# A change to a kernel

A Trainium2 kernel in raw Bass. Each change is traced through the code before it is run; then its result is given, and at the end why.

## The inputs

The reference program's inputs, by name, type and shape:

~~~text
x: float32 [8, 256, 128]
ctx_1024: float32 [8, 256, 128]
mask_BxS2_bf1: bool [8, 256]
L0_xattn_w_q: float32 [128, 128]
L0_xattn_w_k: float32 [128, 128]
L0_xattn_w_v: float32 [128, 128]
L0_xattn_w_o: float32 [128, 128]
L0_ffn_w_gate: int32 [384, 128]
L0_ffn_w_up: int32 [384, 128]
L0_ffn_w_down: int32 [128, 384]
~~~

## The kernel

This version passes the check below. Parts that the changes do not touch are left out, as marked.

~~~python
from contextlib import ExitStack
import concourse.bass as bass
from concourse import mybir
F32 = mybir.dt.float32
BF16 = mybir.dt.bfloat16
I32 = mybir.dt.int32
U8 = mybir.dt.uint8
ALU = mybir.AluOpType
ACT = mybir.ActivationFunctionType
AX = mybir.AxisListType
P = 128
HEADS = 16
DK = 8
PARTS = 3
PRODUCTS = 6
Q_GROUPS = ((2, 1, 3), (1, 4, 2), (0, 1, 1))
K_GROUPS = ((0, 1, 3), (3, 2, 2), (4, 1, 1))
SPREAD = DK * PRODUCTS
MASK_ROW = SPREAD
SHIFT_ROW = MASK_ROW + 1
MAX_ROWS = MASK_ROW + 1
ROWS = SHIFT_ROW + 2
HALF_ROWS = 64
RING = 16
LANES = 4
QUADS = HEADS // LANES
VCOLS = 32
V_RING = 4
WEIGHT_SCALE = 1.0 / 127.0
EPS = 1e-5
ONES_PAIR = 1.0 + 0x3F80 / 2.0**23
def build(nc, x, ctxT, mask, wkq_in, wvo_in, wff_in, out):
    _, B, TT, D = x.shape
    S = TT * P
    HALF = HEADS // 2
    CH = 3
    LAST = B - 1
    SCALE = float(DK) ** -0.5
    with ExitStack() as ctx:
        def sb(name, shape, dt):
            return ctx.enter_context(nc.sbuf_tensor(name, shape, dt))
        def bank(name):
            return ctx.enter_context(nc.psum_tensor(name, [P, 512], F32))
        def sem(name):
            return ctx.enter_context(nc.semaphore(name))
        score_bank = [bank(f"score_bank{i}") for i in range(2)]
        max_bank = [bank(f"max_bank{i}") for i in range(2)]
        pv_bank, post_bank, ffn_bank, prep_bank = (bank(f"{n}_bank") for n in ("pv", "post", "ffn", "prep"))
        k_rows = [nc.dram_tensor(f"k_rows{b}", [SPREAD, HEADS * S], BF16, kind="Internal") for b in range(B)]
        q_rows = [nc.dram_tensor(f"q_rows{b}", [SPREAD, HEADS * S], BF16, kind="Internal") for b in range(B)]
        ident = sb("ident", [P, P], F32)
        ident_bf = sb("ident_bf", [P, P], BF16)
        minus_half = sb("minus_half", [P, B * TT], F32)
        wkq = sb("wkq", [P, 2, D], F32)
        wvo = sb("wvo", [P, 2, D], F32)
        wff_int = sb("wff_int", [P, CH * 3, P], I32)
        wff = sb("wff", [P, CH * 3, P], F32)
        mask_u8 = sb("mask_u8", [B, S], U8)
        mask_f = sb("mask_f", [B, S], F32)
        mask_bias = sb("mask_bias", [B, S], BF16)
        x_all = sb("x_all", [P, B, TT, D], F32)
        ctx_all = sb("ctx_all", [P, B, S], F32)
        x1 = sb("x1", [P, B, TT, D], F32)
        y = sb("y", [P, B, TT, D], F32)
        q_ops = [sb(f"q_ops{i}", [P, HEADS, S], BF16) for i in range(2)]
        k_ops = [sb(f"k_ops{i}", [P, HEADS, S], BF16) for i in range(2)]
        v_ops = [sb(f"v_ops{i}", [P, TT, HEADS // 2, 2, VCOLS], F32) for i in range(V_RING)]
        kq_f = sb("kq_f", [P, 2 * S], F32)
        kq_rest = sb("kq_rest", [P, 2 * S], F32)
# ... lines 70 to 75 left out
        xn1_t = sb("xn1_t", [P, S], F32)
# ... lines 77 to 82 left out
        neg_max = sb("neg_max", [P, 2, TT, HEADS], F32)
# ... lines 84 to 94 left out
        ctx_in = [sem(f"ctx_in{i}") for i in range(4)]
        wkq_loaded, wvo_loaded, wff_loaded, mask_loaded = (sem(f"{w}_loaded") for w in ("wkq", "wvo", "wff", "mask"))
        k_bounced = [sem(f"k_bounced{b}") for b in range(B)]
        q_bounced = [sem(f"q_bounced{b}") for b in range(B)]
        k_spread = [sem(f"k_spread{b}") for b in range(B)]
        q_spread = [sem(f"q_spread{b}") for b in range(B)]
        shift_spread = [[sem(f"shift_spread{b}_{g}") for g in range(2)] for b in range(B)]
        stored = sem("stored")
        ident_zero, ident_ready, consts_ready = sem("ident_zero"), sem("ident_ready"), sem("consts_ready")
        q_filled, k_filled = [sem(f"q_filled{i}") for i in range(2)], [sem(f"k_filled{i}") for i in range(2)]
        v_zero, v_filled = sem("v_zero"), sem("v_filled")
        mask_sub, mask_ready = sem("mask_sub"), sem("mask_ready")
        table_loaded, wff_ready = sem("table_loaded"), sem("wff_ready")
        k_proj, q_proj, kq_proj, v_proj = sem("k_proj"), sem("q_proj"), sem("kq_proj"), sem("v_proj")
        xn1_turned, xn2_turned = sem("xn1_turned"), sem("xn2_turned")
        scores_ready, max_scores_ready = sem("scores_ready"), sem("max_scores_ready")
# ... lines 111 to 114 left out
        k_part1, k_part2, q_part1, q_part2 = (sem(n) for n in ("k_part1", "k_part2", "q_part1", "q_part2"))
        kq_copied = sem("kq_copied")
        xn1_t_ready, xn2_t_ready, attn_t_ready = sem("xn1_t_ready"), sem("xn2_t_ready"), sem("attn_t_ready")
        v_ready, max_t_ready, tanh_ready = sem("v_ready"), sem("max_t_ready"), sem("tanh_ready")
        max_done = sem("max_done")
        stats1_done, moments1_done, var1_done = sem("stats1_done"), sem("moments1_done"), sem("var1_done")
        stats2_done, moments2_done, var2_done = sem("stats2_done"), sem("moments2_done"), sem("var2_done")
        k_rest, k0_part3, q_rest, q0_part3 = (sem(n) for n in ("k_rest", "k0_part3", "q_rest", "q0_part3"))
        recip_done, attn_done, x1_done = sem("recip_done"), sem("attn_done"), sem("x1_done")
        gated_done, hidden_done, y_done = sem("gated_done"), sem("hidden_done"), sem("y_done")
        rstd1_done, xn1_done, rstd2_done, xn2_done = (sem(n) for n in ("rstd1_done", "xn1_done", "rstd2_done",
                                                                       "xn2_done"))
        part1_done, rest_done, part2_done, part3_done = (sem(n) for n in ("part1_done", "rest_done", "part2_done",
                                                                          "part3_done"))
        k1_part3, q1_part3 = sem("k1_part3"), sem("q1_part3")
        max_part1, max_part2 = sem("max_part1"), sem("max_part2")
        block = ctx.enter_context(nc.Block())
        def rows(ops, b, n):
            first = HALF_ROWS * (b % 2)
            return ops[(b // 2) % 2][first:first + n]
        def x_wait(eng, b):
            eng.wait_ge(x_in[min(b, 2)], 16)
        def ctx_wait(eng, b):
            eng.wait_ge(ctx_in[(0, 1, 2, 2, 3, 3, 3, 3)[b]], 16)
        def from_dram(eng, b, side):
            dram, ops, wrote, landed = ((q_rows, q_ops, q_bounced, q_spread), (k_rows, k_ops, k_bounced, k_spread))[side]
            eng.wait_ge(wrote[b], 16 * PARTS)
            if b >= 4:
                eng.wait_ge(scores_ready, HEADS * (b - 3))
            eng.dma_start(rows(ops, b, SPREAD).rearrange("r h s -> r (h s)"), dram[b].ap()).then_inc(landed[b], 16)
        def spread_mask(eng, b):
            first = HALF_ROWS * (b % 2) + MASK_ROW
            eng.dma_start(k_ops[(b // 2) % 2][first:first + 1],
                          mask_bias[b:b + 1, :].rearrange("o (n s) -> o n s", n=1).broadcast_to([1, HEADS, S]))\
                .then_inc(k_spread[b], 16)
        @block.sync
        def _(sp):
            def to_dram(b, side, part):
                dram, groups, landed = ((q_rows, Q_GROUPS, q_bounced), (k_rows, K_GROUPS, k_bounced))[side]
                first, stride, n = groups[part]
                of = kq_parts[:, b % 2, part, S * (1 - side):S * (2 - side)]
                to = dram[b].ap()
                row = HEADS * S
                sp.dma_start(bass.AP(to.tensor, first * DK * row, [(S, P), (stride * DK * row, n), (1, S)]),
                             bass.AP(of.tensor, of.offset, [of.ap[0], (0, n), of.ap[1]])).then_inc(landed[b], 16)
            def spread_shift(b, g):
                first = HALF_ROWS * (b % 2) + SHIFT_ROW
                sp.wait_ge(max_t_ready, 2 * b + g + 1)
                sp.dma_start(q_ops[(b // 2) % 2][first:first + 2, HALF * g:HALF * (g + 1)], max_t[g][:, :])\
                    .then_inc(shift_spread[b][g], 16)
            def store(b):
                sp.wait_ge(y_done, b + 1)
                sp.dma_start(out[:, b], y[:, b]).then_inc(stored, 16)
            sp.dma_start(ctx_all[:, 0], ctxT[:, 0]).then_inc(ctx_in[0], 16)
            sp.dma_start(x_all[:, 0], x[:, 0]).then_inc(x_in[0], 16)
            sp.dma_start(x_all[:, 1], x[:, 1]).then_inc(x_in[1], 16)
            sp.dma_start(ctx_all[:, 1], ctxT[:, 1]).then_inc(ctx_in[1], 16)
            sp.dma_start(x_all[:, 2:B], x[:, 2:B]).then_inc(x_in[2], 16)
            for part, done in enumerate((k_part1, k_part2, k0_part3)):
                sp.wait_ge(done, 1)
                to_dram(0, 1, part)
            for part, done in enumerate((q_part1, q_part2, q0_part3)):
                sp.wait_ge(done, 1)
                to_dram(0, 0, part)
            sp.wait_ge(q_filled[0], 1)
            from_dram(sp, 0, 0)
            sp.dma_start(ctx_all[:, 2:4], ctxT[:, 2:4]).then_inc(ctx_in[2], 16)
            for part, done in enumerate((k_part1, k_part2, k1_part3)):
                sp.wait_ge(done, 1 if part == 2 else 2)
                to_dram(1, 1, part)
            for part, done in enumerate((q_part1, q_part2, q1_part3)):
                sp.wait_ge(done, 1 if part == 2 else 2)
                to_dram(1, 0, part)
            sp.wait_ge(k_filled[0], 1)
            from_dram(sp, 1, 1)
            spread_mask(sp, 1)
            from_dram(sp, 1, 0)
            sp.dma_start(wff_int[:, :, :], wff_in).then_inc(wff_loaded, 16)
            spread_shift(0, 0)
            sp.dma_start(ctx_all[:, 4:B], ctxT[:, 4:B]).then_inc(ctx_in[3], 16)
            for b in range(B):
                spread_shift(b, 1)
                if b + 2 < B:
                    for side in (1, 0):
                        for part, done in enumerate((part1_done, part2_done, part3_done)):
# ... lines 200 to 203 left out
                if b + 2 < B:
                    if b == 0:
                        sp.wait_ge(k_filled[1], 1)
                        sp.wait_ge(q_filled[1], 1)
                    from_dram(sp, b + 2, 1)
                    spread_mask(sp, b + 2)
# ... lines 210 to 214 left out
            sp.wait_ge(stored, 16 * B)
        @block.tensor
        def _(pe):
            def scores(b, k, t):
                n = HEADS * b + k
                if t == 0:
                    if k % HALF == 0:
                        pe.wait_ge(shift_spread[b][k // HALF], 16)
                    if n >= 2:
                        pe.wait_ge(probs_ready, n - 1)
                mm = pe.matmul(score_bank[k % 2][:, t * S:(t + 1) * S], rows(k_ops, b, ROWS)[:, k, t * P:(t + 1) * P],
                               rows(q_ops, b, ROWS)[:, k, :], start=True, stop=True)
                if t == TT - 1:
                    mm.then_inc(scores_ready, 1)
            def max_scores(b, k, t):
                n = HEADS * b + k
                if t == 0:
                    if k == 0:
                        pe.wait_ge(k_spread[b], 32)
                        pe.wait_ge(q_spread[b], 16)
                    if n >= 2:
                        pe.wait_ge(max_done, n - 1)
                mm = pe.matmul(max_bank[k % 2][:, t * S:(t + 1) * S],
                               rows(q_ops, b, MAX_ROWS)[:, k, t * P:(t + 1) * P],
                               rows(k_ops, b, MAX_ROWS)[:, k, :], start=True, stop=True)
                if t == TT - 1:
                    mm.then_inc(max_scores_ready, 1)
            def turn_xn1(b, to):
                pe.wait_ge(xn1_done, b + 1)
                for t in range(TT):
                    mm = pe.transpose(to[:, t * P:(t + 1) * P], xn1[:, t], ident[:, :])
                mm.then_inc(xn1_turned, 1)
            def project_k(b, to):
                ctx_wait(pe, b)
                return pe.matmul(to, wkq[:, 0], ctx_all[:, b], start=True, stop=True)
            def project_q(b, to):
                pe.wait_ge(xn1_t_ready, b + 1)
                return pe.matmul(to, wkq[:, 1], xn1_t[:, :], start=True, stop=True)
            def project_v(b, to):
                for t in range(TT):
                    mm = pe.matmul(to[:, t * P:(t + 1) * P], ctx_all[:, b, t * P:(t + 1) * P], wvo[:, 0],
                                   start=True, stop=True)
                mm.then_inc(v_proj, 1)
            def turn_max(b, g, to):
                pe.wait_ge(max_part2, 2 * b + g + 1)
                turned = to[:, :].bitcast(BF16)
                for t in range(TT):
                    mm = pe.transpose(turned[0:2 * HALF, t * P:(t + 1) * P],
                                      max_parts[:, g, t].rearrange("p i h -> p (i h)"), ident_bf[:, :])
                mm.then_inc(max_turned, 1)
            def times_v(b, quad):
                pe.wait_ge(probs_ready, HEADS * b + LANES * (quad + 1))
# ... lines 267 to 302 left out
            def turn_xn2(b):
                pe.wait_ge(xn2_done, b + 1)
                for t in range(TT):
                    mm = pe.transpose(post_bank[:, t * P:(t + 1) * P], xn2[:, t], ident[:, :])
                mm.then_inc(xn2_turned, 1)
            def project_gate(b, c, to):
                pe.wait_ge(xn2_t_ready, b + 1)
                pe.matmul(to[:, 0:S], wff[:, 2 * c], xn2_t[:, :], start=True, stop=True)
            def project_up(b, c, to):
                pe.matmul(to[:, S:2 * S], wff[:, 2 * c + 1], xn2_t[:, :], start=True, stop=True).then_inc(gate_up, 1)
            def project_gate_up(b, c, to):
                project_gate(b, c, to)
                project_up(b, c, to)
            def project_down(b, t, to):
                pe.wait_ge(hidden_done, CH * (b + 1))
                for c in range(CH):
                    mm = pe.matmul(to[:, t * P:(t + 1) * P], hidden[:, c, t * P:(t + 1) * P], wff[:, 2 * CH + c],
                                   start=c == 0, stop=c == CH - 1)
                if t == TT - 1:
                    mm.then_inc(down_done, 1)
            def both(b, k):
                for n in (k, k + 1):
                    for t in range(TT):
                        scores(b, n, t)
                        if b < LAST:
                            max_scores(b + 1, n, t)
            def keep_warm(n, to):
                for _ in range(n):
                    pe.matmul(to[:, 0:P], ident_bf[:, :], ident_bf[:, :], start=True, stop=True)
            def max_head(b, k):
                for t in range(TT):
                    max_scores(b, k, t)
            pe.wait_ge(ident_ready, 2)
            keep_warm(18, pv_bank)
            pe.wait_ge(wkq_loaded, 16)
            project_k(0, score_bank[0][:, 0:S]).then_inc(k_proj, 1)
            project_k(1, max_bank[0][:, 0:S]).then_inc(k_proj, 1)
            keep_warm(16, pv_bank)
            turn_xn1(0, score_bank[1])
            keep_warm(6, pv_bank)
            project_q(0, ffn_bank[:, 0:S]).then_inc(q_proj, 1)
            pe.wait_ge(wvo_loaded, 16)
            project_v(0, post_bank)
            turn_xn1(1, prep_bank)
            keep_warm(6, pv_bank)
            project_q(1, score_bank[1][:, 0:S]).then_inc(q_proj, 1)
            pe.wait_ge(v_ready, 1)
            project_v(1, post_bank)
            keep_warm(40, pv_bank)
            pe.wait_ge(k_rest, 2)
            for k in range(HEADS):
                max_head(0, k)
                keep_warm(4, pv_bank)
                if k == 8:
                    turn_xn1(2, prep_bank)
                if k == 10:
                    pe.wait_ge(v_ready, 2)
                    turn_max(0, 0, post_bank)
                if k == 12:
                    pe.wait_ge(xn1_t_ready, 3)
                    project_k(2, prep_bank[:, 0:S])
                    project_q(2, prep_bank[:, S:2 * S]).then_inc(kq_proj, 1)
            pe.wait_ge(q_rest, 2)
            for b in range(LAST):
                prep = b + 3 < B
                both(b, 0)
                if b >= 2:
                    turn_xn2(b - 2)
                if b == 0:
                    pe.wait_ge(kq_copied, 1)
                elif b + 2 < B:
                    pe.wait_ge(v_ready, b + 3)
                else:
                    pe.wait_ge(max_t_ready, 2 * b + 1)
                turn_max(b, 1, prep_bank)
                if b >= 1:
                    times_v(b - 1, 3)
# ... lines 380 to 390 left out
                if b == 0:
                    pe.wait_ge(v_ready, 3)
                    turn_xn1(3, prep_bank)
                if b >= 1:
# ... lines 395 to 482 left out
        def _(act):
            def exp(b, k):
                n = HEADS * b + k
                if k % LANES == 0 and n >= RING:
                    act.wait_ge(pv_done, n // LANES - RING // LANES + 1)
                act.wait_ge(scores_ready, n + 1)
                act.activation(probs[:, k % RING].rearrange("p t s -> p (t s)"), score_bank[k % 2][:, :], ACT.Exp,
                               scale=SCALE).then_inc(probs_ready, 1)
            def copy_max_t(b, g, of):
                act.wait_ge(max_turned, 2 * b + g + 1)
                if b:
                    act.wait_ge(shift_spread[b - 1][g], 16)
                act.activation(max_t[g][:, :], of[:, :].bitcast(BF16)[0:2 * HALF, 0:S], ACT.Copy)\
                    .then_inc(max_t_ready, 1)
# ... lines 497 to 502 left out
            def copy_attn_t(b):
                act.wait_ge(attn_turned, b + 1)
                if b:
                    act.wait_ge(attn_proj, b)
                act.activation(attn_t[:, :], post_bank[:, 0:S], ACT.Copy).then_inc(attn_t_ready, 1)
            def copy_xn1_t(b, of):
                act.wait_ge(xn1_turned, b + 1)
                if b:
                    if b <= 2:
                        act.wait_ge(q_proj, b)
                    else:
                        act.wait_ge(kq_proj, b - 2)
                act.activation(xn1_t[:, :], of[:, 0:S], ACT.Copy).then_inc(xn1_t_ready, 1)
            def copy_xn2_t(b):
                act.wait_ge(xn2_turned, b + 1)
                if b:
                    act.wait_ge(gate_up, CH * b)
                act.activation(xn2_t[:, :], post_bank[:, 0:S], ACT.Copy).then_inc(xn2_t_ready, 1)
            def copy_kq(b):
                act.wait_ge(kq_proj, b - 1)
                if b > 2:
                    act.wait_ge(rest_done, b - 2)
                act.activation(kq_f[:, :], prep_bank[:, :], ACT.Copy).then_inc(kq_copied, 1)
            def part1(b, part, proj, of, lo, done):
                act.wait_ge(proj, b + 1)
                act.activation(kq_parts[:, b, part, lo:lo + S], of, ACT.Copy).then_inc(done, 1)
            def place_v(b, of):
                act.wait_ge(v_proj, b + 1)
                if b < V_RING:
                    act.wait_ge(v_filled, b + 1)
                else:
                    act.wait_ge(pv_done, QUADS * (b - V_RING + 1))
                to = v_ops[b % V_RING][:, :, :, :, :]
                act.activation(bass.AP(to.tensor, to.offset, [to.ap[0], (2 * VCOLS, TT * HEADS // 2), (VCOLS + DK, 2),
                                                              (1, DK)]),
                               of[:, 0:TT * D].rearrange("p (n s d) -> p n s d", s=2, d=DK), ACT.Copy)\
                    .then_inc(v_ready, 1)
            def gate_tanh(b, c, of):
                n = CH * b + c
                act.wait_ge(gate_up, n + 1)
                if n >= 2:
                    act.wait_ge(gated_done, n - 1)
                act.activation(tanh[:, n % 2], of[:, 0:S], ACT.Tanh, scale=0.5 * WEIGHT_SCALE).then_inc(tanh_ready, 1)
            act.dma_start(wkq[:, :, :], wkq_in).then_inc(wkq_loaded, 16)
            act.dma_start(wvo[:, :, :], wvo_in).then_inc(wvo_loaded, 16)
            act.dma_start(mask_u8[:, :], mask).then_inc(mask_loaded, 16)
            act.wait_ge(ident_ready, 1)
            act.activation(tanh[:, 0, 0:1], ident[:, 0:1], ACT.Exp).then_inc(table_loaded, 1)
            act.activation(k_ops[1][:, :, :].rearrange("p h s -> p (h s)").bitcast(F32),
                           ident[:, 0:1].broadcast_to([P, HEADS * S // 2]), ACT.Copy, bias=ONES_PAIR, scale=0.0)\
                .then_inc(k_filled[1], 1)
            part1(0, 0, k_proj, score_bank[0][:, 0:S], 0, k_part1)
            part1(0, 1, k_rest, kq_rest[:, 0:S], 0, k_part2)
            part1(1, 0, k_proj, max_bank[0][:, 0:S], 0, k_part1)
            copy_xn1_t(0, score_bank[1])
            part1(0, 0, q_proj, ffn_bank[:, 0:S], S, q_part1)
            part1(1, 1, k_rest, kq_f[:, 0:S], 0, k_part2)
            part1(0, 1, q_rest, kq_rest[:, S:2 * S], S, q_part2)
            act.wait_ge(mask_ready, 1)
            act.wait_ge(k_filled[0], 1)
            spread_mask(act, 0)
            from_dram(act, 0, 1)
            place_v(0, post_bank)
            copy_xn1_t(1, prep_bank)
            part1(1, 0, q_proj, score_bank[1][:, 0:S], S, q_part1)
            part1(1, 1, q_rest, kq_f[:, S:2 * S], S, q_part2)
            place_v(1, post_bank)
            copy_xn1_t(2, prep_bank)
            copy_max_t(0, 0, post_bank)
            copy_kq(2)
            act.wait_ge(wff_loaded, 16)
            act.activation(wff[:, :, :], wff_int[:, :, :], ACT.Copy).then_inc(wff_ready, 1)
            for b in range(LAST):
                exp(b, 0)
                exp(b, 1)
                if b >= 2:
# ... lines 579 to 589 left out
                    copy_xn1_t(b + 3, prep_bank)
                if b >= 2:
                    gate_tanh(b - 2, 0, ffn_bank)
                exp(b, 6)
                exp(b, 7)
                if b + 3 < B:
                    copy_kq(b + 3)
                if b >= 1:
                    copy_attn_t(b - 1)
                exp(b, 8)
                exp(b, 9)
                copy_max_t(b + 1, 0, prep_bank)
                exp(b, 10)
# ... lines 603 to 643 left out
            gate_tanh(b, 1, score_bank[1])
            gate_tanh(b, 2, max_bank[1])
        @block.vector
        def _(dve):
            def head_max(b, k):
                dve.wait_ge(max_scores_ready, HEADS * b + k + 1)
                dve.tensor_reduce(neg_max[:, b % 2, :, k], max_bank[k % 2][:, :].rearrange("p (t s) -> p t s", t=TT),
                                  AX.X, ALU.max, negate=True).then_inc(max_done, 1)
            def parts_of_max(b, g):
                of = neg_max[:, b % 2, :, HALF * g:HALF * (g + 1)]
                dve.wait_ge(max_done, HEADS * b + HALF * (g + 1))
                dve.tensor_copy(max_parts[:, g, :, 0], of).then_inc(max_part1, 1)
                dve.wait_ge(max_part1, 2 * b + g + 1)
                dve.tensor_tensor(max_parts[:, g, :, 1], of, max_parts[:, g, :, 0], ALU.subtract)\
                    .then_inc(max_part2, 1)
            def stats_of_x(b):
                x_wait(dve, b)
                for t in range(TT):
                    ins = dve.bn_stats(stats1[:, b, t], x_all[:, b, t])
                ins.then_inc(stats1_done, 1)
            def moments_of_x(b):
                dve.wait_ge(stats1_done, b + 1)
                for t in range(TT):
                    ins = dve.bn_aggr(moments1[:, b, t], stats1[:, b, t])
                ins.then_inc(moments1_done, 1)
            def eps_of_x(b):
                dve.wait_ge(moments1_done, b + 1)
                dve.tensor_scalar(var1[:, TT * b:TT * (b + 1)], moments1[:, b, :, 1], EPS, None, ALU.add)\
                    .then_inc(var1_done, 1)
            def normalise_x(b):
                dve.wait_ge(rstd1_done, b + 1)
                if b:
                    dve.wait_ge(xn1_turned, b)
                for t in range(TT):
                    n = TT * b + t
                    ins = dve.tensor_scalar(xn1[:, t], x_all[:, b, t], moments1[:, b, t, 0:1], rstd1[:, n:n + 1],
                                            ALU.subtract, ALU.mult)
                ins.then_inc(xn1_done, 1)
            def rest(b, part1, of, to, lo, done):
                dve.wait_ge(part1, b + 1)
                dve.tensor_tensor(to[:, lo:lo + S], of, kq_parts[:, b, 0, lo:lo + S], ALU.subtract).then_inc(done, 1)
            def part3(part2, lo, done):
                dve.wait_ge(part2, 1)
                dve.tensor_tensor(kq_parts[:, 0, 2, lo:lo + S], kq_rest[:, lo:lo + S], kq_parts[:, 0, 1, lo:lo + S],
                                  ALU.subtract).then_inc(done, 1)
            def reciprocals(b):
                dve.wait_ge(pv_turned, b + 1)
                turned = post_bank[:, :].rearrange("p (n c) -> p n c", c=VCOLS)
                dve.reciprocal(recip[:, :, :], turned[:, :, 2 * DK:2 * DK + 2]).then_inc(recip_done, 1)
# ... lines 693 to 700 left out
            def residual(b):
                dve.wait_ge(attn_proj, b + 1)
                dve.tensor_tensor(x1[:, b], post_bank[:, 0:TT * D].rearrange("p (t d) -> p t d", t=TT), x_all[:, b],
                                  ALU.add).then_inc(x1_done, 1)
            def stats_of_x1(b):
                dve.wait_ge(x1_done, b + 1)
                for t in range(TT):
                    ins = dve.bn_stats(stats2[:, t], x1[:, b, t])
                ins.then_inc(stats2_done, 1)
# ... lines 710 to 716 left out
            def eps_of_x1(b):
                dve.wait_ge(moments2_done, b + 1)
                dve.tensor_scalar(var2[:, :], moments2[:, :, 1], EPS, None, ALU.add).then_inc(var2_done, 1)
            def hide(b, c, of):
                n = CH * b + c
                dve.wait_ge(tanh_ready, n + 1)
                dve.scalar_tensor_tensor(out=gated[:, n % 2], in0=tanh[:, n % 2], scalar=1.0, in1=of[:, 0:S],
                                         op0=ALU.add, op1=ALU.mult).then_inc(gated_done, 1)
                dve.wait_ge(gated_done, n + 1)
                dve.tensor_tensor(hidden[:, c], of[:, S:2 * S], gated[:, n % 2], ALU.mult).then_inc(hidden_done, 1)
            def output(b, of):
                dve.wait_ge(down_done, b + 1)
                dve.scalar_tensor_tensor(out=y[:, b], in0=of[:, 0:TT * D].rearrange("p (t d) -> p t d", t=TT),
                                         scalar=0.5 * WEIGHT_SCALE**3, in1=x1[:, b], op0=ALU.mult, op1=ALU.add)\
                    .then_inc(y_done, 1)
            def fill_q(i):
                dve.memset(q_ops[i][:, :, :].rearrange("p h s -> p (h s)").bitcast(F32), ONES_PAIR)\
                    .then_inc(q_filled[i], 1)
            fill_q(0)
            fill_q(1)
            stats_of_x(0)
            moments_of_x(0)
            eps_of_x(0)
            rest(0, k_part1, score_bank[0][:, 0:S], kq_rest, 0, k_rest)
            part3(k_part2, 0, k0_part3)
            normalise_x(0)
            stats_of_x(1)
            moments_of_x(1)
            eps_of_x(1)
            rest(1, k_part1, max_bank[0][:, 0:S], kq_f, 0, k_rest)
            dve.wait_ge(mask_loaded, 16)
            dve.tensor_scalar(mask_f[:, :], mask_u8[:, :], -1.0, 3e38, ALU.add, ALU.mult).then_inc(mask_sub, 1)
            normalise_x(1)
            rest(0, q_part1, ffn_bank[:, 0:S], kq_rest, S, q_rest)
            dve.wait_ge(mask_sub, 1)
            dve.tensor_scalar(mask_bias[:, :], mask_f[:, :], 1e3, None, ALU.mult).then_inc(mask_ready, 1)
            part3(q_part2, S, q0_part3)
            stats_of_x(2)
            moments_of_x(2)
            eps_of_x(2)
            rest(1, q_part1, score_bank[1][:, 0:S], kq_f, S, q_rest)
            stats_of_x(3)
            moments_of_x(3)
            eps_of_x(3)
            for k in range(HEADS):
                head_max(0, k)
                if k == HALF - 1:
                    parts_of_max(0, 0)
            parts_of_max(0, 1)
            for b in range(LAST):
                head_max(b + 1, 0)
                head_max(b + 1, 1)
                if b >= 3:
                    hide(b - 3, 2, ffn_bank)
                head_max(b + 1, 2)
# ... lines 772 to 777 left out
                    reciprocals(b - 1)
                    normalise(b - 1)
                head_max(b + 1, 6)
                head_max(b + 1, 7)
                if b >= 2:
                    hide(b - 2, 0, ffn_bank)
                if b < 2:
                    for c in range(2 * b + 4, 2 * b + 6):
                        stats_of_x(c)
                        moments_of_x(c)
                        eps_of_x(c)
                head_max(b + 1, 8)
                head_max(b + 1, 9)
                if b >= 1:
# ... lines 792 to 838 left out
        def _(pool):
            def root_of_x(b):
                pool.wait_ge(var1_done, b + 1)
                pool.tensor_tensor(rstd1[:, TT * b:TT * (b + 1)], var1[:, TT * b:TT * (b + 1)],
                                   minus_half[:, TT * b:TT * (b + 1)], ALU.pow).then_inc(rstd1_done, 1)
            def normalise_x(b):
                pool.wait_ge(rstd1_done, b + 1)
                pool.wait_ge(xn1_turned, b)
                for t in range(TT):
                    n = TT * b + t
                    ins = pool.tensor_scalar(xn1[:, t], x_all[:, b, t], moments1[:, b, t, 0:1], rstd1[:, n:n + 1],
                                             ALU.subtract, ALU.mult)
                ins.then_inc(xn1_done, 1)
            def part3_of_1(part2, lo, done):
                pool.wait_ge(part2, 2)
                pool.tensor_tensor(kq_parts[:, 1, 2, lo:lo + S], kq_f[:, lo:lo + S], kq_parts[:, 1, 1, lo:lo + S],
                                   ALU.subtract).then_inc(done, 1)
            def split_kq(b):
                pool.wait_ge(kq_copied, b - 1)
                pool.wait_ge(k_bounced[b - 2], 16 * PARTS)
                pool.wait_ge(q_bounced[b - 2], 16 * PARTS)
                pool.tensor_copy(kq_parts[:, b % 2, 0], kq_f[:, :]).then_inc(part1_done, 1)
                pool.wait_ge(part1_done, b - 1)
                pool.tensor_tensor(kq_rest[:, :], kq_f[:, :], kq_parts[:, b % 2, 0], ALU.subtract)\
                    .then_inc(rest_done, 1)
                pool.wait_ge(rest_done, b - 1)
                pool.tensor_copy(kq_parts[:, b % 2, 1], kq_rest[:, :]).then_inc(part2_done, 1)
            def part3_kq(b):
                pool.wait_ge(part2_done, b - 1)
                pool.tensor_tensor(kq_parts[:, b % 2, 2], kq_rest[:, :], kq_parts[:, b % 2, 1], ALU.subtract)\
                    .then_inc(part3_done, 1)
            def parts_of_max(b, g):
                of = neg_max[:, b % 2, :, HALF * g:HALF * (g + 1)]
                pool.wait_ge(max_done, HEADS * b + HALF * (g + 1))
                pool.tensor_copy(max_parts[:, g, :, 0], of).then_inc(max_part1, 1)
                pool.wait_ge(max_part1, 2 * b + g + 1)
                pool.tensor_tensor(max_parts[:, g, :, 1], of, max_parts[:, g, :, 0], ALU.subtract)\
                    .then_inc(max_part2, 1)
            def root_of_x1(b):
                pool.wait_ge(var2_done, b + 1)
                pool.tensor_tensor(rstd2[:, :], var2[:, :], minus_half[:, 0:TT], ALU.pow).then_inc(rstd2_done, 1)
# ... lines 880 to 887 left out
            def fill_v(i):
                to = v_ops[i][:, :, :, :, :]
                pool.memset(to, 0.0).then_inc(v_zero, 1)
                pool.wait_ge(v_zero, i + 1)
                pool.memset(bass.AP(to.tensor, to.offset + 2 * DK, [to.ap[0], (2 * VCOLS, TT * HEADS // 2),
                                                                    (VCOLS + 1, 2)]), 1.0).then_inc(v_filled, 1)
            pool.memset(ident[:, :], 0.0).then_inc(ident_zero, 1)
            pool.memset(ident_bf[:, :], 0.0).then_inc(ident_zero, 1)
            pool.memset(minus_half[:, :], -0.5).then_inc(consts_ready, 1)
            pool.wait_ge(ident_zero, 2)
            for m in (ident, ident_bf):
                pool.affine_select(out=m[:, :], in_=m[:, :], compare_op=ALU.not_equal, fill=1.0, base=0,
                                   pattern=[[-1, P]], channel_multiplier=1).then_inc(ident_ready, 1)
            pool.memset(k_ops[0][:, :, :].rearrange("p h s -> p (h s)").bitcast(F32), ONES_PAIR)\
                .then_inc(k_filled[0], 1)
            pool.wait_ge(consts_ready, 1)
            root_of_x(0)
            root_of_x(1)
            part3_of_1(k_part2, 0, k1_part3)
            fill_v(0)
            part3_of_1(q_part2, S, q1_part3)
            root_of_x(2)
            normalise_x(2)
            fill_v(1)
            root_of_x(3)
            split_kq(2)
            part3_kq(2)
            fill_v(2)
            fill_v(3)
            for b in range(LAST):
                if b + 3 < B:
                    normalise_x(b + 3)
                parts_of_max(b + 1, 0)
                if b + 3 < B:
                    split_kq(b + 3)
# ... lines 923 to 932 left out
INPUTS = ("x", "ctxT", "mask", "w_kq", "w_vo", "w_ff")
def kernel(x, ctx_1024, mask_BxS2_bf1, L0_xattn_w_q, L0_xattn_w_k, L0_xattn_w_v, L0_xattn_w_o, L0_ffn_w_gate,
# ... lines 935 to 938 left out
    def by_place(w):
        w = np.asarray(w)
        return w.reshape(HEADS, DK, w.shape[1]).transpose(2, 1, 0).reshape(w.shape[1], HEADS * DK)
    def by_lane(w):
        w = np.asarray(w)
        return w.reshape(-1, 2, 2, LANES, DK).transpose(0, 1, 3, 2, 4).reshape(w.shape)
# ... lines 945 to 960 left out
    aps = [nc.dram_tensor(name, arrays[name].shape, mybir.dt.from_np(arrays[name].dtype), kind="ExternalInput").ap()
           for name in INPUTS]
    out = nc.dram_tensor("out", by_row.shape, F32, kind="ExternalOutput").ap()
# ... lines 964 to 967 left out
~~~

## The check

Each version is built for the chip and then run in the instruction-level simulator with its race detector on. The run must end, and the outputs must be finite and agree with the reference within bounds. A version can fail by a data race, a semaphore race, a deadlock, NaN or inf, wrong values, a read of memory that it has not written, or a refusal by the build. The simulator fills memory that was never written with NaN and refuses most reads of bytes that still belong to an earlier tile.

## Change 1, to the kernel above

~~~diff
--- before.py
+++ after.py
@@ -29,6 +29,8 @@
 WEIGHT_SCALE = 1.0 / 127.0
 EPS = 1e-5
 ONES_PAIR = 1.0 + 0x3F80 / 2.0**23
+GROUP = 32
+OF_GROUP = GROUP // DK
 def build(nc, x, ctxT, mask, wkq_in, wvo_in, wff_in, out):
     _, B, TT, D = x.shape
     S = TT * P
@@ -58,6 +60,14 @@
         mask_u8 = sb("mask_u8", [B, S], U8)
         mask_f = sb("mask_f", [B, S], F32)
         mask_bias = sb("mask_bias", [B, S], BF16)
+        w_heads = sb("w_heads", [P, 2, D], F32)
+        head_rows = sb("head_rows", [P, OF_GROUP], F32)
+        k_heads = sb("k_heads", [P, OF_GROUP, S], F32)
+        q_heads = sb("q_heads", [P, S], F32)
+        ones_row = sb("ones_row", [P, P], BF16)
+        mask0_u8 = sb("mask0_u8", [P, S], U8)
+        mask0_f = sb("mask0_f", [P, S], F32)
+        mask0 = sb("mask0", [P, S], BF16)
         x_all = sb("x_all", [P, B, TT, D], F32)
         ctx_all = sb("ctx_all", [P, B, S], F32)
         x1 = sb("x1", [P, B, TT, D], F32)
@@ -98,6 +108,10 @@
         q_bounced = [sem(f"q_bounced{b}") for b in range(B)]
         k_spread = [sem(f"k_spread{b}") for b in range(B)]
         q_spread = [sem(f"q_spread{b}") for b in range(B)]
+        mask0_loaded = sem("mask0_loaded")
+        head_rows_ready, k_heads_ready, q_heads_ready = sem("head_rows_ready"), sem("k_heads_ready"), sem("q_heads_ready")
+        q_heads_proj, w_heads_ready = sem("q_heads_proj"), sem("w_heads_ready")
+        ones_ready, mask0_sub, mask0_ready = sem("ones_ready"), sem("mask0_sub"), sem("mask0_ready")
         shift_spread = [[sem(f"shift_spread{b}_{g}") for g in range(2)] for b in range(B)]
         stored = sem("stored")
         ident_zero, ident_ready, consts_ready = sem("ident_zero"), sem("ident_ready"), sem("consts_ready")
@@ -128,6 +142,7 @@
                                                                           "part3_done"))
         k1_part3, q1_part3 = sem("k1_part3"), sem("q1_part3")
         max_part1, max_part2 = sem("max_part1"), sem("max_part2")
+        first_max_bank = max_bank + score_bank
         block = ctx.enter_context(nc.Block())
         def rows(ops, b, n):
             first = HALF_ROWS * (b % 2)
@@ -165,7 +180,6 @@
             def store(b):
                 sp.wait_ge(y_done, b + 1)
                 sp.dma_start(out[:, b], y[:, b]).then_inc(stored, 16)
-            sp.dma_start(ctx_all[:, 0], ctxT[:, 0]).then_inc(ctx_in[0], 16)
             sp.dma_start(x_all[:, 0], x[:, 0]).then_inc(x_in[0], 16)
             sp.dma_start(x_all[:, 1], x[:, 1]).then_inc(x_in[1], 16)
             sp.dma_start(ctx_all[:, 1], ctxT[:, 1]).then_inc(ctx_in[1], 16)
@@ -176,12 +190,11 @@
             for part, done in enumerate((q_part1, q_part2, q0_part3)):
                 sp.wait_ge(done, 1)
                 to_dram(0, 0, part)
-            sp.wait_ge(q_filled[0], 1)
-            from_dram(sp, 0, 0)
-            sp.dma_start(ctx_all[:, 2:4], ctxT[:, 2:4]).then_inc(ctx_in[2], 16)
             for part, done in enumerate((k_part1, k_part2, k1_part3)):
                 sp.wait_ge(done, 1 if part == 2 else 2)
                 to_dram(1, 1, part)
+            sp.wait_ge(q_filled[0], 1)
+            from_dram(sp, 0, 0)
             for part, done in enumerate((q_part1, q_part2, q1_part3)):
                 sp.wait_ge(done, 1 if part == 2 else 2)
                 to_dram(1, 0, part)
@@ -189,8 +202,9 @@
             from_dram(sp, 1, 1)
             spread_mask(sp, 1)
             from_dram(sp, 1, 0)
+            spread_shift(0, 0)
+            sp.dma_start(ctx_all[:, 2:4], ctxT[:, 2:4]).then_inc(ctx_in[2], 16)
             sp.dma_start(wff_int[:, :, :], wff_in).then_inc(wff_loaded, 16)
-            spread_shift(0, 0)
             sp.dma_start(ctx_all[:, 4:B], ctxT[:, 4:B]).then_inc(ctx_in[3], 16)
             for b in range(B):
                 spread_shift(b, 1)
@@ -218,6 +232,10 @@
             def scores(b, k, t):
                 n = HEADS * b + k
                 if t == 0:
+                    if n == 0:
+                        pe.wait_ge(k_spread[0], 32)
+                        pe.wait_ge(q_spread[0], 16)
+                        pe.wait_ge(max_done, HEADS)
                     if k % HALF == 0:
                         pe.wait_ge(shift_spread[b][k // HALF], 16)
                     if n >= 2:
@@ -232,8 +250,7 @@
                     if k == 0:
                         pe.wait_ge(k_spread[b], 32)
                         pe.wait_ge(q_spread[b], 16)
-                    if n >= 2:
-                        pe.wait_ge(max_done, n - 1)
+                    pe.wait_ge(max_done, n - 1)
                 mm = pe.matmul(max_bank[k % 2][:, t * S:(t + 1) * S],
                                rows(q_ops, b, MAX_ROWS)[:, k, t * P:(t + 1) * P],
                                rows(k_ops, b, MAX_ROWS)[:, k, :], start=True, stop=True)
@@ -329,40 +346,69 @@
             def keep_warm(n, to):
                 for _ in range(n):
                     pe.matmul(to[:, 0:P], ident_bf[:, :], ident_bf[:, :], start=True, stop=True)
-            def max_head(b, k):
-                for t in range(TT):
-                    max_scores(b, k, t)
+            def first_max_scores(k):
+                if k == 0:
+                    pe.wait_ge(q_heads_ready, 1)
+                    pe.wait_ge(ones_ready, 1)
+                    pe.wait_ge(mask0_ready, 1)
+                if k % 4 == 0:
+                    pe.wait_ge(k_heads_ready, k // 4 + 1)
+                if k >= 4:
+                    pe.wait_ge(max_done, k - 3)
+                r = GROUP * (k % 4)
+                to = first_max_bank[k % 4]
+                for t in range(TT):
+                    pe.matmul(to[:, t * S:(t + 1) * S], q_heads[r:r + GROUP, t * P:(t + 1) * P],
+                              k_heads[r:r + GROUP, k // 4], start=True, stop=False)
+                    mm = pe.matmul(to[:, t * S:(t + 1) * S], ones_row[r:r + 1, :], mask0[r:r + 1, :],
+                                   start=False, stop=True)
+                mm.then_inc(max_scores_ready, 1)
+            def project_for_heads(side, to, of):
+                pe.wait_ge(w_heads_ready, side + 1)
+                return pe.matmul(to, w_heads[:, side], of, start=True, stop=True)
             pe.wait_ge(ident_ready, 2)
-            keep_warm(18, pv_bank)
+            keep_warm(18, max_bank[0])
             pe.wait_ge(wkq_loaded, 16)
-            project_k(0, score_bank[0][:, 0:S]).then_inc(k_proj, 1)
-            project_k(1, max_bank[0][:, 0:S]).then_inc(k_proj, 1)
-            keep_warm(16, pv_bank)
-            turn_xn1(0, score_bank[1])
-            keep_warm(6, pv_bank)
+            ctx_wait(pe, 0)
+            project_for_heads(0, pv_bank[:, S:2 * S], ctx_all[:, 0])
+            project_k(0, pv_bank[:, 0:S]).then_inc(k_proj, 1)
+            project_k(1, prep_bank[:, 0:S]).then_inc(k_proj, 1)
+            keep_warm(8, max_bank[0])
+            turn_xn1(0, score_bank[0])
+            keep_warm(6, max_bank[0])
+            pe.wait_ge(xn1_t_ready, 1)
+            project_for_heads(1, post_bank[:, 0:S], xn1_t[:, :]).then_inc(q_heads_proj, 1)
             project_q(0, ffn_bank[:, 0:S]).then_inc(q_proj, 1)
+            keep_warm(4, max_bank[0])
+            first_max_scores(0)
+            turn_xn1(1, post_bank)
+            first_max_scores(1)
+            first_max_scores(2)
+            project_q(1, post_bank[:, 0:S]).then_inc(q_proj, 1)
+            first_max_scores(3)
+            first_max_scores(4)
+            first_max_scores(5)
             pe.wait_ge(wvo_loaded, 16)
-            project_v(0, post_bank)
-            turn_xn1(1, prep_bank)
-            keep_warm(6, pv_bank)
-            project_q(1, score_bank[1][:, 0:S]).then_inc(q_proj, 1)
-            pe.wait_ge(v_ready, 1)
-            project_v(1, post_bank)
-            keep_warm(40, pv_bank)
+            pe.wait_ge(q_rest, 1)
+            project_v(0, ffn_bank)
+            first_max_scores(6)
+            first_max_scores(7)
             pe.wait_ge(k_rest, 2)
-            for k in range(HEADS):
-                max_head(0, k)
-                keep_warm(4, pv_bank)
-                if k == 8:
-                    turn_xn1(2, prep_bank)
-                if k == 10:
-                    pe.wait_ge(v_ready, 2)
-                    turn_max(0, 0, post_bank)
-                if k == 12:
-                    pe.wait_ge(xn1_t_ready, 3)
-                    project_k(2, prep_bank[:, 0:S])
-                    project_q(2, prep_bank[:, S:2 * S]).then_inc(kq_proj, 1)
+            project_v(1, prep_bank)
+            first_max_scores(8)
+            turn_xn1(2, pv_bank)
+            first_max_scores(9)
+            first_max_scores(10)
             pe.wait_ge(q_rest, 2)
+            turn_max(0, 0, post_bank)
+            first_max_scores(11)
+            first_max_scores(12)
+            pe.wait_ge(xn1_t_ready, 3)
+            project_k(2, pv_bank[:, 0:S])
+            project_q(2, pv_bank[:, S:2 * S]).then_inc(kq_proj, 1)
+            first_max_scores(13)
+            first_max_scores(14)
+            first_max_scores(15)
             for b in range(LAST):
                 prep = b + 3 < B
                 both(b, 0)
@@ -370,6 +416,7 @@
                     turn_xn2(b - 2)
                 if b == 0:
                     pe.wait_ge(kq_copied, 1)
+                    pe.wait_ge(v_ready, 2)
                 elif b + 2 < B:
                     pe.wait_ge(v_ready, b + 3)
                 else:
@@ -518,11 +565,11 @@
                 if b:
                     act.wait_ge(gate_up, CH * b)
                 act.activation(xn2_t[:, :], post_bank[:, 0:S], ACT.Copy).then_inc(xn2_t_ready, 1)
-            def copy_kq(b):
+            def copy_kq(b, of):
                 act.wait_ge(kq_proj, b - 1)
                 if b > 2:
                     act.wait_ge(rest_done, b - 2)
-                act.activation(kq_f[:, :], prep_bank[:, :], ACT.Copy).then_inc(kq_copied, 1)
+                act.activation(kq_f[:, :], of[:, :], ACT.Copy).then_inc(kq_copied, 1)
             def part1(b, part, proj, of, lo, done):
                 act.wait_ge(proj, b + 1)
                 act.activation(kq_parts[:, b, part, lo:lo + S], of, ACT.Copy).then_inc(done, 1)
@@ -543,33 +590,45 @@
                 if n >= 2:
                     act.wait_ge(gated_done, n - 1)
                 act.activation(tanh[:, n % 2], of[:, 0:S], ACT.Tanh, scale=0.5 * WEIGHT_SCALE).then_inc(tanh_ready, 1)
+            def k_of_heads(j):
+                if j == 0:
+                    act.wait_ge(head_rows_ready, 1)
+                act.activation(k_heads[:, j], pv_bank[:, S:2 * S], ACT.Copy, scale=head_rows[:, j:j + 1])\
+                    .then_inc(k_heads_ready, 1)
             act.dma_start(wkq[:, :, :], wkq_in).then_inc(wkq_loaded, 16)
+            act.dma_start(ctx_all[:, 0], ctxT[:, 0]).then_inc(ctx_in[0], 16)
+            act.dma_start(mask0_u8[:, :], mask[0:1, :].broadcast_to([P, S])).then_inc(mask0_loaded, 16)
+            act.dma_start(mask_u8[:, :], mask).then_inc(mask_loaded, 16)
             act.dma_start(wvo[:, :, :], wvo_in).then_inc(wvo_loaded, 16)
-            act.dma_start(mask_u8[:, :], mask).then_inc(mask_loaded, 16)
             act.wait_ge(ident_ready, 1)
             act.activation(tanh[:, 0, 0:1], ident[:, 0:1], ACT.Exp).then_inc(table_loaded, 1)
-            act.activation(k_ops[1][:, :, :].rearrange("p h s -> p (h s)").bitcast(F32),
-                           ident[:, 0:1].broadcast_to([P, HEADS * S // 2]), ACT.Copy, bias=ONES_PAIR, scale=0.0)\
-                .then_inc(k_filled[1], 1)
-            part1(0, 0, k_proj, score_bank[0][:, 0:S], 0, k_part1)
+            part1(0, 0, k_proj, pv_bank[:, 0:S], 0, k_part1)
+            k_of_heads(0)
             part1(0, 1, k_rest, kq_rest[:, 0:S], 0, k_part2)
-            part1(1, 0, k_proj, max_bank[0][:, 0:S], 0, k_part1)
-            copy_xn1_t(0, score_bank[1])
+            for j in range(1, OF_GROUP):
+                k_of_heads(j)
+            part1(1, 0, k_proj, prep_bank[:, 0:S], 0, k_part1)
+            copy_xn1_t(0, score_bank[0])
+            act.wait_ge(q_heads_proj, 1)
+            act.activation(q_heads[:, :], post_bank[:, 0:S], ACT.Copy).then_inc(q_heads_ready, 1)
             part1(0, 0, q_proj, ffn_bank[:, 0:S], S, q_part1)
             part1(1, 1, k_rest, kq_f[:, 0:S], 0, k_part2)
+            copy_xn1_t(1, post_bank)
             part1(0, 1, q_rest, kq_rest[:, S:2 * S], S, q_part2)
+            part1(1, 0, q_proj, post_bank[:, 0:S], S, q_part1)
             act.wait_ge(mask_ready, 1)
             act.wait_ge(k_filled[0], 1)
             spread_mask(act, 0)
             from_dram(act, 0, 1)
-            place_v(0, post_bank)
-            copy_xn1_t(1, prep_bank)
-            part1(1, 0, q_proj, score_bank[1][:, 0:S], S, q_part1)
             part1(1, 1, q_rest, kq_f[:, S:2 * S], S, q_part2)
-            place_v(1, post_bank)
-            copy_xn1_t(2, prep_bank)
+            place_v(0, ffn_bank)
+            place_v(1, prep_bank)
+            copy_xn1_t(2, pv_bank)
             copy_max_t(0, 0, post_bank)
-            copy_kq(2)
+            copy_kq(2, pv_bank)
+            act.activation(k_ops[1][:, :, :].rearrange("p h s -> p (h s)").bitcast(F32),
+                           ident[:, 0:1].broadcast_to([P, HEADS * S // 2]), ACT.Copy, bias=ONES_PAIR, scale=0.0)\
+                .then_inc(k_filled[1], 1)
             act.wait_ge(wff_loaded, 16)
             act.activation(wff[:, :, :], wff_int[:, :, :], ACT.Copy).then_inc(wff_ready, 1)
             for b in range(LAST):
@@ -593,7 +652,7 @@
                 exp(b, 6)
                 exp(b, 7)
                 if b + 3 < B:
-                    copy_kq(b + 3)
+                    copy_kq(b + 3, prep_bank)
                 if b >= 1:
                     copy_attn_t(b - 1)
                 exp(b, 8)
@@ -647,7 +706,8 @@
         def _(dve):
             def head_max(b, k):
                 dve.wait_ge(max_scores_ready, HEADS * b + k + 1)
-                dve.tensor_reduce(neg_max[:, b % 2, :, k], max_bank[k % 2][:, :].rearrange("p (t s) -> p t s", t=TT),
+                bank = max_bank[k % 2] if b else first_max_bank[k % 4]
+                dve.tensor_reduce(neg_max[:, b % 2, :, k], bank[:, :].rearrange("p (t s) -> p t s", t=TT),
                                   AX.X, ALU.max, negate=True).then_inc(max_done, 1)
             def parts_of_max(b, g):
                 of = neg_max[:, b % 2, :, HALF * g:HALF * (g + 1)]
@@ -733,33 +793,44 @@
                 dve.memset(q_ops[i][:, :, :].rearrange("p h s -> p (h s)").bitcast(F32), ONES_PAIR)\
                     .then_inc(q_filled[i], 1)
             fill_q(0)
-            fill_q(1)
+            dve.wait_ge(ident_ready, 1)
+            dve.tensor_reduce(head_rows[:, :], ident[:, :].rearrange("p (g j d) -> p j g d", j=OF_GROUP, d=DK), AX.XY,
+                              ALU.max).then_inc(head_rows_ready, 1)
+            dve.wait_ge(wkq_loaded, 16)
+            for side in range(2):
+                dve.tensor_copy(w_heads[:, side].rearrange("p (g j d) -> p g j d", j=OF_GROUP, d=DK),
+                                wkq[:, side].rearrange("p (d j g) -> p g j d", d=DK, j=OF_GROUP))\
+                    .then_inc(w_heads_ready, 1)
             stats_of_x(0)
             moments_of_x(0)
             eps_of_x(0)
-            rest(0, k_part1, score_bank[0][:, 0:S], kq_rest, 0, k_rest)
+            rest(0, k_part1, pv_bank[:, 0:S], kq_rest, 0, k_rest)
+            dve.wait_ge(mask0_loaded, 16)
+            dve.tensor_scalar(mask0_f[:, :], mask0_u8[:, :], -1.0, 3e38, ALU.add, ALU.mult).then_inc(mask0_sub, 1)
             part3(k_part2, 0, k0_part3)
             normalise_x(0)
             stats_of_x(1)
             moments_of_x(1)
             eps_of_x(1)
-            rest(1, k_part1, max_bank[0][:, 0:S], kq_f, 0, k_rest)
+            rest(1, k_part1, prep_bank[:, 0:S], kq_f, 0, k_rest)
+            dve.wait_ge(mask0_sub, 1)
+            dve.tensor_scalar(mask0[:, :], mask0_f[:, :], 1e3, None, ALU.mult).then_inc(mask0_ready, 1)
             dve.wait_ge(mask_loaded, 16)
             dve.tensor_scalar(mask_f[:, :], mask_u8[:, :], -1.0, 3e38, ALU.add, ALU.mult).then_inc(mask_sub, 1)
             normalise_x(1)
             rest(0, q_part1, ffn_bank[:, 0:S], kq_rest, S, q_rest)
+            part3(q_part2, S, q0_part3)
             dve.wait_ge(mask_sub, 1)
             dve.tensor_scalar(mask_bias[:, :], mask_f[:, :], 1e3, None, ALU.mult).then_inc(mask_ready, 1)
-            part3(q_part2, S, q0_part3)
-            stats_of_x(2)
-            moments_of_x(2)
-            eps_of_x(2)
-            rest(1, q_part1, score_bank[1][:, 0:S], kq_f, S, q_rest)
-            stats_of_x(3)
-            moments_of_x(3)
-            eps_of_x(3)
             for k in range(HEADS):
                 head_max(0, k)
+                if k == 1:
+                    rest(1, q_part1, post_bank[:, 0:S], kq_f, S, q_rest)
+                if k == 3:
+                    stats_of_x(2)
+                if k == 4:
+                    moments_of_x(2)
+                    eps_of_x(2)
                 if k == HALF - 1:
                     parts_of_max(0, 0)
             parts_of_max(0, 1)
@@ -781,8 +852,12 @@
                 head_max(b + 1, 7)
                 if b >= 2:
                     hide(b - 2, 0, ffn_bank)
-                if b < 2:
-                    for c in range(2 * b + 4, 2 * b + 6):
+                if b == 0:
+                    stats_of_x(3)
+                    moments_of_x(3)
+                    eps_of_x(3)
+                if b in (1, 2):
+                    for c in range(2 * b + 2, 2 * b + 4):
                         stats_of_x(c)
                         moments_of_x(c)
                         eps_of_x(c)
@@ -898,6 +973,7 @@
             for m in (ident, ident_bf):
                 pool.affine_select(out=m[:, :], in_=m[:, :], compare_op=ALU.not_equal, fill=1.0, base=0,
                                    pattern=[[-1, P]], channel_multiplier=1).then_inc(ident_ready, 1)
+            pool.memset(ones_row[:, :], 1.0).then_inc(ones_ready, 1)
             pool.memset(k_ops[0][:, :, :].rearrange("p h s -> p (h s)").bitcast(F32), ONES_PAIR)\
                 .then_inc(k_filled[0], 1)
             pool.wait_ge(consts_ready, 1)
@@ -909,10 +985,12 @@
             root_of_x(2)
             normalise_x(2)
             fill_v(1)
-            root_of_x(3)
+            pool.memset(q_ops[1][:, :, :].rearrange("p h s -> p (h s)").bitcast(F32), ONES_PAIR)\
+                .then_inc(q_filled[1], 1)
             split_kq(2)
             part3_kq(2)
             fill_v(2)
+            root_of_x(3)
             fill_v(3)
             for b in range(LAST):
                 if b + 3 < B:
~~~

### Trace

1. The diff, hunk by hunk.
- Constants GROUP = 32 and OF_GROUP = 4.
- New SBUF: w_heads, head_rows, k_heads, q_heads, ones_row, mask0_u8, mask0_f, mask0.
- New semaphores for these buffers. `first_max_bank = max_bank + score_bank` has four banks.
- sync: ctx_all[:, 0] moves to ACT. from_dram(0, 0) moves after the k bounces of batch 1. ctx_all[:, 2:4] and wff_int move behind spread_shift(0, 0).
- tensor: batch 0 maxima come from first_max_scores. The prologue uses pv, prep, post, ffn and score_bank[0] differently. scores gains waits at n == 0, and loop b == 0 gains v_ready 2.
- scalar: copy_kq takes a bank, k_of_heads is new, and the k_ops[1] fill is late.
- vector: head_max picks its bank. fill_q(1) goes, the head_rows, w_heads and mask0 work comes, and stats 2 and 3 come later.
- gpsimd: ones_row, the q_ops[1] fill, and root_of_x(3) moved after fill_v(2).

2. Do the head layouts agree? by_place gives column d*16 + h. The copy reads `"p (d j g) -> p g j d"` with h = 4j + g, and writes column 32g + 8j + d. Head 6 has g = 2 and j = 1, so r = 64 and k_heads[64:96, 1]. head_rows[:, 1] is 1 where (p % 32)//8 == 1. The other 24 rows contribute zero. The values agree.

3. Operand legality. Row starts are 0, 32, 64 and 96. ones_row[r:r+1] and mask0[r:r+1] share that row group. The second matmul has start=False over columns just written. The t = 1 start clears bits only, after t = 0 has finished. Head k always uses bank k % 4 and row group k % 4, so heads from different row tiles do not meet in one bank. mask0 is 0 or -inf times one, as mask_bias already was. GpSimd touches no PSUM.

4. Who writes the new buffers first? w_heads follows wkq_loaded, and PE waits `w_heads_ready, side + 1`. mask0 follows mask0_loaded and mask0_sub. q_heads follows q_heads_proj. ones_row increments ones_ready. k_ops[1] and q_ops[1] are filled before SP's k_filled[1] and q_filled[1] waits. All are ordered.

5. Is pv_bank safe? PE writes S:2S and 0:S, then increments k_proj. ACT part1 reads 0:S, then k_of_heads(0) reads S:2S. DVE rest(0) waits only k_part1, so it may read 0:S while k_of_heads(0) reads S:2S. The Trainium skill's PSUM page says that reads by two engines in one bank and quadrant collide too. No semaphore separates this pair. Both accesses are reads, so the bytes themselves do not race. k_of_heads(1..3) come after k_part2, whose activation waited k_rest 1, so they do not overlap rest(0). This stays an open bank-conflict risk.

6. Is pv_bank overwritten too early? turn_xn1(2, pv_bank) needs k_of_heads(3) finished. PE waited q_heads_ready, incremented by a later ACT instruction, and the ACT queue is strict FIFO. PE also waited k_rest 2. copy_xn1_t(2) precedes project_k(2) by xn1_t_ready 3. Closed.

7. The other banks. post: first_max_scores(0) waits q_heads_ready before turn_xn1(1). project_q(1) waits xn1_t_ready 2, and turn_max waits q_rest 2. ffn: project_v(0) waits q_rest 1. prep: project_v(1) waits k_rest 2, and the new v_ready 2 guards turn_max(0, 1). score banks: scores(0, 0) waits max_done 16. max_scores(1, 0) has n = 16 and waits 15, while bank 0 was last read by head 12 at max_done 13. max_scores(1, 1) waits 16, and head 13 gave 14.

8. Prologue progress. first_max_scores(4) needs max_done 1. DVE at k = 1 waits q_part1 2, from project_q(1), issued before head 3. turn_xn1(2) needs eps_of_x(2) at k = 4, and head 4 is already issued. project_k(2) needs ctx_in[2]. SP issues that after max_t_ready 1, which comes from turn_max(0, 0) earlier in PE order. The last heads, 13 to 15, need max_done 10, 11 and 12. The prologue runs through.

9. kq_f reuse: copy_kq(2) follows xn1_turned 3, so it follows gpsimd normalise_x(2), issued after part3_of_1(q_part2). SP's spread_mask(1) follows q_part2 2, and ACT gives that increment after its mask_ready wait. Both closed.

10. Loop b = 0: who feeds turn_xn1(3, prep_bank)? It waits `xn1_done, b + 1`, value 4, from gpsimd normalise_x(3). That waits rstd1_done 4 from root_of_x(3), which waits `var1_done, b + 1` = 4. The fourth increment is now eps_of_x(3), which DVE runs only after `head_max(b + 1, 7)` at b = 0. Before the change it ran ahead of every head_max.

11. What does head_max(1, 7) need? It needs max_scores_ready 24, from max_scores(1, 7) inside both(0, 6). scores(0, 7) needs probs_ready 6, from exp(0, 5). ACT can give that, since `copy_xn1_t(b + 3, prep_bank)` stands just before exp(0, 6). So the question is whether PE reaches both(0, 6) before turn_xn1(3).

12. The call of both(0, 6) is not printed. The printed neighbours bear on it. After both(b, 0) PE does turn_xn2, and ACT has its b >= 2 block after exp(b, 1). copy_xn1_t(3) sits before exp(0, 6), which matches a transpose after both(0, 4). The next stage, copy_kq(3), sits after exp(0, 7), matching a projection after both(0, 6). reciprocals(b - 1) stands before head_max(b + 1, 6), at the same depth. Under that order a ring forms: PE waits xn1_done 4, gpsimd waits var1_done 4, DVE waits max_scores_ready for head 6 of batch 1, and PE never issues it.

13. If turn_xn1(3) came after both(0, 6) instead, DVE would pass head 7 and the loop would merely stall. fill_v(2) before root_of_x(3) does let place_v(2) finish, so the v_ready 3 wait alone does not hang. Later batches are safe: stats 4 and 5 at b = 1 and 6 and 7 at b = 2. x(4) is needed at b = 1, though, and normalise_x(4) in gpsimd waits for the same late place, after head_max(2, 7). That repeats the dependence in the next batch.

14. Weighing. Layout, new buffers and bank handovers close. Two faults remain: the unordered pair of reads in pv_bank, and the moved eps_of_x(3), whose consumer stands early in loop b = 0. The second would occur on every schedule if the pipeline order is as the printed lines imply, though the deciding PE line is left out. The forecast is a hang in the first trip of the main loop, with the bank conflict as the alternative.

Verdict before the run: it deadlocks (chance of passing: 36 in 100).

### Result

The version failed with a data race.

~~~text
PsumBankConflict: PSUM bank conflict (core 0): DVE READ(pv_bank) and the earlier Activation READ(pv_bank) both use PSUM bank 4, partitions 0-31, and nothing orders them: the earlier instruction is Activation instruction #8 and engine DVE is only synchronized with Activation instructions through #7.
Prior Instruction I-1943 : ACT Activation wait:S[head_rows_ready]>=1 out=[dt.float32@k_heads_set:[[1024, 128], [1, 256]]] in=[dt.float32@pv_bank_set+256:[[512, 128], [1, 256]], 0, dt.float32@head_rows_set:[[4, 128], [1, 1]], 0] func=ActivationFunctionType.Copy  update:S[k_heads_ready]++1
Current Instruction I-2521 : DVE TensorTensor wait:S[k_part1]>=1 out=[dt.float32@kq_rest_set:[[512, 128], [1, 256]]] in=[dt.float32@pv_bank_set:[[512, 128], [1, 256]], dt.bfloat16@kq_parts_set:[[3072, 128], [1, 256]]] op=AluOpType.subtract  update:S[k_rest]++1
~~~

## Trying a fix

Step 5 found it: I-1943, ACT's `k_of_heads(0)`, and I-2521, DVE's `rest(0)`, both read bank 4, and `k_part1` covers ACT only through #7. The repair can order them; running `k_of_heads(0)` behind `part1(0, 1, k_rest, ...)`, as `k_of_heads(1)` to `k_of_heads(3)` already do, adds no semaphore.

~~~diff
--- before.py
+++ after.py
@@ -604,7 +604,6 @@
             act.activation(tanh[:, 0, 0:1], ident[:, 0:1], ACT.Exp).then_inc(table_loaded, 1)
             part1(0, 0, k_proj, pv_bank[:, 0:S], 0, k_part1)
-            k_of_heads(0)
             part1(0, 1, k_rest, kq_rest[:, 0:S], 0, k_part2)
-            for j in range(1, OF_GROUP):
+            for j in range(OF_GROUP):
                 k_of_heads(j)
             part1(1, 0, k_proj, prep_bank[:, 0:S], 0, k_part1)
~~~

`part1(0, 1, k_rest, ...)` waits for the increment of `rest(0)`, so every `k_of_heads` read follows it in ACT's queue. `rest(0)` needs only `k_part1`, so no ring forms, and `k_heads_ready` still reaches 4. The other printed prologue banks are handed over by semaphores. The risk is the late `eps_of_x(3)` of steps 10 to 12: if the left-out PE lines put `turn_xn1(3, prep_bank)` before `both(0, 6)`, the run now hangs, which is likelier than not. Chance of passing: 30 in 100.

The patched version deadlocked.

~~~text
DeadlockException: Deadlock detected!
simulate(): machine quiescent with 40 timeline(s) still parked — deadlock:
  core 0 I-116: parked on SemWait { wait: SyncWait { sync_type: semaphore, id: 208, ant_name: Some("max_t_ready"), wait_mode: sem_ge_imm, wait_value: Some(3), wait_reg: None }, receive_overhead_ns: 0 }
  core 0 I-2007: parked on SemWait { wait: SyncWait { sync_type: semaphore, id: 186, ant_name: Some("xn1_turned"), wait_mode: sem_ge_imm, wait_value: Some(4), wait_reg: None }, receive_overhead_ns: 4 }
  core 0 I-2616: parked on SemWait { wait: SyncWait { sync_type: semaphore, id: 189, ant_name: Some("max_scores_ready"), wait_mode: sem_ge_imm, wait_value: Some(23), wait_reg: None }, receive_overhead_ns: 7 }
  core 0 I-2618: parked on DeviceAcquire { device: Engine { engine: DVE, component: WAIT_STAGE }, role: OTHER, parts: DeviceParts { mask: 65535, mode: 0 } }
[cut]
~~~

### A second try, on top of the first

The first fault is gone; the hang it hid now shows, in the part of the message printed before the cut. I-2616 waits for `max_scores_ready` 23, which is `head_max(1, 6)`; I-2007 waits for `xn1_turned` 4, which is `copy_xn1_t(3)`. PE likely issues `turn_xn1(3, prep_bank)` before `both(0, 6)` and waits for `xn1_done` 4. Pool's `normalise_x(3)` needs `root_of_x(3)`, which needs `var1_done` 4, and the change put `eps_of_x(3)` behind `head_max(1, 7)`. The repair puts that increment before the main loop; behind `parts_of_max(0, 1)` it still comes later than it once did. The new `b in (1, 2)` repeats the slip: `eps_of_x(4)` would follow `head_max(2, 7)` although batch 4 is normalised in trip 1. Batches 4 to 7 return to trips 0 and 1.

~~~diff
--- before.py
+++ after.py
@@ -834,4 +834,7 @@
                     parts_of_max(0, 0)
             parts_of_max(0, 1)
+            stats_of_x(3)
+            moments_of_x(3)
+            eps_of_x(3)
             for b in range(LAST):
                 head_max(b + 1, 0)
@@ -852,10 +855,6 @@
                 if b >= 2:
                     hide(b - 2, 0, ffn_bank)
-                if b == 0:
-                    stats_of_x(3)
-                    moments_of_x(3)
-                    eps_of_x(3)
-                if b in (1, 2):
-                    for c in range(2 * b + 2, 2 * b + 4):
+                if b < 2:
+                    for c in range(2 * b + 4, 2 * b + 6):
                         stats_of_x(c)
                         moments_of_x(c)
~~~

`eps_of_x(3)` now needs only `x_in[2]` and DVE's own earlier work, so Pool can reach `normalise_x(3)` and PE its transpose before DVE needs head 6. The order of `var1_done` stays 0 to 7, and trips 0 and 1 prepare batches 4 to 7 as in the passing kernel. What remains is the value check of the new batch 0 maxima and a left-out reader or writer of the rearranged banks; the printed handovers close. Chance of passing: 80 in 100.

The patched version passed the check.

The run confirms that with both moves no race or hang remains and the values agree; the patched version was not run on a chip. The patch cures both faults. It gives up the overlap of `k_of_heads(0)` with `rest(0)` and part of the postponed statistics. The place of `turn_xn1(3, prep_bank)` is inferred from the printed neighbours, since the PE lines that decide it are left out, and the waits of PE and Pool are not in the printed part of the message. The return of batches 4 to 7 was not tested alone, so its need is not proven.

## Why change 1 failed

The deciding rule, from the Trainium skill's PSUM page, is that two engines must not touch one bank and quadrant together, reads included, even at disjoint columns. Before the change `part1(0, 0, ...)` and `rest(0, ...)` shared `score_bank[0]`, but `k_part1` ordered them, and ACT's next PSUM read was in `max_bank[0]`.

A chip would be harmed whenever the reads overlap: the page measured ScalarE and VectorE reads together raising `PSUM_COLLISION` and mostly returning wrong data. The overlap is possible here, since `k_part1` releases `rest(0, ...)` when `part1` ends and `k_of_heads(0)` is next in ACT's queue; it was not run on a chip.

The second fault is a ring of waits. An in-order queue must not place an increment behind a wait that needs that increment through other engines. Before the change DVE ran `eps_of_x(3)` ahead of every `head_max`, and `eps_of_x(4)` in trip 0, one trip before batch 4 was normalised.

The trace in hindsight. Step 5 found the exact pair and the missing semaphore but ended with "This stays an open bank-conflict risk", adding that "the bytes themselves do not race". The simulator reports such a pair as a data race, and no semaphore orders the pair, so the step had already shown the fault.

Step 14 is where the forecast went wrong. It ranked a hang above the conflict, although `rest(0, ...)` runs in the prologue, long before the main loop. Comparing where the two faults stand in the program would have put the bank conflict first.

The hang was real all the same. The first try removed the conflict, and the run then parked DVE and ACT on the waits that step 12's ring calls for. Its PE order was inferred from the printed neighbours, and the run agrees with it.

Step 13 contradicts itself: it calls later batches safe and then finds the same dependence for `normalise_x(4)`. No run met that second ring alone; the patched version moves it away together with the first.

To carry over. When a change puts a second product in a PSUM bank, list every TensorE, ScalarE and VectorE access to that bank, reads of disjoint columns included, and require that semaphores, directly or through a chain of waits, order each pair on different engines that shares a quadrant. An unordered pair is a fault already, ranked by where it is first met. When a change moves an increment later in a queue, check that no wait now ahead of it needs that increment through other engines.
